# A change to a kernel

A Trainium2 kernel in raw Bass. Each change is traced through the code before it is run; then its result is given, and at the end why.

## The inputs

From the reference program:

~~~python
kernel_name = 'mk_xattn_ffn_d1_seqx_r8_e438d3'
~~~

The reference program's inputs, by name, type and shape:

~~~text
x: float32 [64, 64, 128]
ctx_1024: float32 [64, 64, 128]
mask_BxS2_ff1: float32 [64, 64]
L0_xattn_Wq: float32 [128, 128]
L0_xattn_bq: float32 [128]
L0_xattn_Wk: float32 [128, 128]
L0_xattn_bk: float32 [128]
L0_xattn_Wv: float32 [128, 128]
L0_xattn_bv: float32 [128]
L0_xattn_Wo: float32 [128, 128]
L0_xattn_bo: float32 [128]
L0_ffn_gate_w: float32 [128, 8]
L0_ffn_c_fc: float32 [8, 128, 512]
L0_ffn_fc_bias: float32 [8, 1, 512]
L0_ffn_c_proj: float32 [8, 512, 128]
L0_ffn_proj_bias: float32 [8, 1, 128]
~~~

## The kernel

This version passes the check below. Parts that the changes do not touch are left out, as marked.

~~~python
from contextlib import ExitStack
import concourse.bass as bass
import numpy as np
from concourse import mybir
F32 = mybir.dt.float32
F32R = mybir.dt.float32r
BF16 = mybir.dt.bfloat16
I32 = mybir.dt.int32
U32 = mybir.dt.uint32
ALU = mybir.AluOpType
ACT = mybir.ActivationFunctionType
AX = mybir.AxisListType
P = 128
TG = 4
NOWHERE = 1.0e6
EPS = 1e-5
def wait_before(engine, sem, value, met):
    if not isinstance(value, int):
        value = engine.compute_val(value)
    engine.wait_ge(met, 1)
    engine.wait_ge(sem, value)
def wait_later(engine, sem, value):
    if not isinstance(value, int) or value > 0:
        engine.wait_ge(sem, value)
class Chain:
    def __init__(self, engine, sem, per, turn):
        self.engine, self.sem, self.per, self.base, self.k = engine, sem, per, turn * per, 0
    def step(self, instruction):
        self.k += 1
        instruction.then_inc(self.sem, 1)
        self.engine.wait_ge(self.sem, self.base + self.k)
    def mark(self, instruction):
        self.k += 1
        instruction.then_inc(self.sem, 1)
    def end(self):
        assert self.k == self.per, (self.k, self.per)
def xattn_moe(nc, x, ctx_in, mask, wq, bq, wk, bk, wv, bv, wo, bo, gate_w, c_fc, fc_bias, c_proj, proj_bias, out):
    B, S, D = x.shape
    E, _, HID = c_fc.shape
    N = B * S
    H, DH = 16, D // 16
    PAIRS = H // 2
    GROUPS = N // (TG * P)
    TILES = N // P
    BG = TG * P // S
    TOK = TG * P
    CAP = int(1.25 * N * 2 / E)
    J = CAP // P
    SURE = 8
    HC = HID // P
    LINE = 2 * N
    ROW = D + 3
    SCALE = float(np.float32(1.0) / np.sqrt(np.float32(DH)))
    LOOPS = (GROUPS - 2) // 2
# ... lines 55 to 58 left out
    lines = nc.dram_tensor("lines", [E * LINE, ROW], F32, kind="Internal").ap()
    lines_fill = lines.rearrange("(e l) r -> e l r", e=E)[:, N:N + CAP, :].rearrange("e (p j) r -> p e (j r)", p=P)
    out_rows = out.rearrange("b s d -> (b s) d")
    with ExitStack() as stack:
        def sb(name, shape, dt=F32):
            return stack.enter_context(nc.sbuf_tensor(name, shape, dt))
        def sem(name):
            return stack.enter_context(nc.semaphore(name))
        bank = [stack.enter_context(nc.psum_tensor(f"bank{i}", [P, 512], F32)) for i in range(8)]
# ... lines 68 to 71 left out
        before = sb("before", [P, P], BF16)
# ... lines 73 to 93 left out
        mask_p = sb("mask_p", [B, 3, S], BF16)
        fc_b = sb("fc_b", [P, E * HC])
        fc_e = [sb(f"fc_e{i}", [P, HC]) for i in range(2)]
        pj_b = sb("pj_b", [P, E, D])
        res = sb("res", [P, TILES, D])
# ... lines 99 to 142 left out
        fc_s = [sb(f"fc_s{i}", [P, HID]) for i in range(2)]
        pj_s = [sb(f"pj_s{i}", [P, HC, D]) for i in range(2)]
        xsT = [[sb(f"xsT{i}_{part}", [P, CAP], F32R) for part in ("high", "low")] for i in range(2)]
        fc_r = [[sb(f"fc_r{i}_{part}", [P, HID], F32R) for part in ("high", "low")] for i in range(2)]
        hT = sb("hT", [P, HC, CAP])
        y_s = [k_blk[0][:, 0:3, :].rearrange("p a b -> p (a b)")[:, 0:CAP].rearrange("p (j d) -> p j d", d=D),
               k_blk[0][:, 4:7, :].rearrange("p a b -> p (a b)")[:, 0:CAP].rearrange("p (j d) -> p j d", d=D)]
        y_at = [sb(f"y_at{i}", [P, J], I32) for i in range(2)]
# ... lines 151 to 153 left out
        names = """bo_loaded gate_loaded w_loaded wk_loaded small_loaded x_loaded0 x_loaded ctx_loaded0 ctx_loaded1 k_placed0 k_placed1 mask_placed stats_done ones_made
            consts_made fill_made filled setup v_bias_done out_bias_done heads_made inverted ln1_step rstd1_half rstd1_done rstd2_half centred
            xn_done xT_done cT_done k_done q_done v_done attn_done x2T_done logits_done ranks_done bias_done ffn_loaded keys_cleared0 keys_cleared1 values_cleared
            xT_copied cT_copied k_copied q_copied v_copied x2T_copied biased
# ... lines 158 to 160 left out
            window_step long_step long_done start_done xs_loaded0 xs_loaded1 fc_loaded0 fc_loaded1 pj_loaded0 pj_loaded1
            xsT_done xsT_step xsT_split fc_step fc_split up_done gelu_done down_done slot_step y_done y_step y_scattered0 y_scattered1
            stored""".split()
        s = {n: sem(n) for n in names}
        x_loaded0, ln1_step = s["x_loaded0"], s["ln1_step"]
        ctx_loaded, k_placed = [s["ctx_loaded0"], s["ctx_loaded1"]], [s["k_placed0"], s["k_placed1"]]
        scattered, xs_loaded = [s["scattered0"], s["scattered1"]], [s["xs_loaded0"], s["xs_loaded1"]]
        fc_loaded, pj_loaded = [s["fc_loaded0"], s["fc_loaded1"]], [s["pj_loaded0"], s["pj_loaded1"]]
        piece_loaded = [sem(f"piece_loaded{i}") for i in range(2)]
        y_scattered = [s["y_scattered0"], s["y_scattered1"]]
        AHEAD = 2
        LN1_STEPS, LN2_STEPS, ROUTE_STEPS, PLACE_STEPS, WINDOW_STEPS, SLOT_STEPS = 7, 8, 11, 7, 6, 6
        MIDDLE = dict(logits=0, choose=1, exp_gap=2, cT=0, xT=1, k=1, q=2, join1=2, attn=3, v=4, ranks=2, place=3, residual=5,
                      join0=6, normalise2=6, x2T=7)
        LAST = dict(logits=0, choose=1, exp_gap=2, ranks=1, place=2, join1=1, attn=2, residual=4, normalise2=6, x2T=7,
                    join0=6)
        def groups(engine, body):
            body(0, 0, 0, True, False)
            body(1, 0, 1, False, False)
            with engine.Fori(1, GROUPS // 2 - 1) as i:
                body(2 * i, i, 0, False, False)
                body(2 * i + 1, i, 1, False, False)
            body(GROUPS - 2, GROUPS // 2 - 1, 0, False, False)
            body(GROUPS - 1, GROUPS // 2 - 1, 1, False, True)
        def experts(engine, body):
            body(0, 0, 0, False)
            body(1, 0, 1, False)
            with engine.Fori(1, E // 2 - 1) as i:
                body(2 * i, i, 0, False)
                body(2 * i + 1, i, 1, False)
            body(E - 2, E // 2 - 1, 0, False)
            body(E - 1, E // 2 - 1, 1, True)
        block = stack.enter_context(nc.Block())
        @block.sync
        def _(sp):
            def load_ctx(g, par):
                sp.dma_start(ctx_s[par][:, :, :], ctx_v[:, bass.ds(g * TG, TG), :]).then_inc(ctx_loaded[par], 16)
            def store_residual(g):
                wait_before(sp, s["res_done"], g + 1, s["consts_made"])
                sp.dma_start(out_v[:, bass.ds(g * TG, TG), :], res[:, bass.ds(g * TG, TG), :]).then_inc(s["stored"], 16)
            def place_keys(g, par):
                wait_before(sp, s["k_copied"], g + 1, s["consts_made"])
                for pair in range(PAIRS):
                    r = slice(2 * DH * pair, 2 * DH * (pair + 1))
                    sp.dma_start(k_blk[par][r, pair, :], kT[r, :]).then_inc(k_placed[par], 16)
            load_ctx(0, 0)
# ... lines 207 to 211 left out
            load_ctx(1, 1)
            sp.wait_ge(s["consts_made"], 1)
            sp.wait_ge(s["keys_cleared0"], 1)
            place_keys(0, 0)
# ... lines 216 to 220 left out
            def body(g, half, par, first, last):
                if not (last or first):
                    wait_before(sp, s["cT_done"], g, s["consts_made"])
                    load_ctx(g + 1, 1 - par)
                if not last:
                    if not first:
                        wait_before(sp, s["scores_done"], BG * g, s["consts_made"])
                    place_keys(g + 1, 1 - par)
                if not first:
                    store_residual(g - 1)
            groups(sp, body)
            store_residual(GROUPS - 1)
            def load_weights(e, par):
                sp.dma_start(fc_s[par][:, :], c_fc.rearrange("e d h -> d e h")[:, bass.ds(e, 1), :].rearrange("d e h -> d (e h)")
                             ).then_inc(fc_loaded[par], 16)
                sp.dma_start(pj_s[par][:, :, :], c_proj.rearrange("e (c p) d -> p e c d", p=P)[:, bass.ds(e, 1), :, :]
                             .rearrange("p e c d -> p (e c) d")).then_inc(pj_loaded[par], 16)
            def window_start(e):
                return sp.value_load(start_i[0:1, bass.ds(e, 1)], min_val=0, max_val=E * LINE - CAP)
            def load_window(par, start):
                sp.dma_start(xs[par][:, :, :], lines[bass.ds(start, CAP), :].rearrange("(j p) r -> p j r", p=P)
                             ).then_inc(xs_loaded[par], 16)
            load_weights(0, 0)
            load_weights(1, 1)
            sp.wait_ge(s["start_done"], 1)
            starts = [window_start(e) for e in range(2)]
            for par in range(2):
                sp.wait_ge(scattered[par], 16 * 2 * TG * GROUPS // 2)
            for i, (j0, j1) in enumerate(((0, 4), (4, 8), (8, J))):
                sp.dma_start(xs[0][:, j0:j1, :], lines[bass.ds(starts[0], CAP), :].rearrange("(j p) r -> p j r", p=P)[:, j0:j1, :]
                             ).then_inc(s["xs_loaded0"] if i == 2 else piece_loaded[i], 16)
            load_window(1, starts[1])
            with sp.Fori(0, E // 2 - 1) as i:
                for par in range(2):
                    e = 2 * i + par
                    wait_before(sp, s["down_done"], J * (e + 1), s["consts_made"])
                    load_weights(e + 2, par)
                    wait_before(sp, s["slot_step"], SLOT_STEPS * (e + 1), s["consts_made"])
                    wait_before(sp, s["xsT_done"], 3 * (e + 1), s["consts_made"])
                    load_window(par, window_start(e + 2))
            sp.wait_ge(s["stored"], 16 * GROUPS)
        @block.gpsimd
        def _(pool):
            pool.memset(ident[:, :], 0.0).then_inc(s["consts_made"], 1)
            pool.memset(before[:, :], 1.0).then_inc(s["consts_made"], 1)
            pool.wait_ge(s["consts_made"], 2)
            pool.affine_select(out=ident[:, :], in_=ident[:, :], compare_op=ALU.not_equal, fill=1.0, base=0,
                               pattern=[[-1, P]], channel_multiplier=1).then_inc(s["consts_made"], 1)
            pool.affine_select(out=before[:, :], in_=before[:, :], compare_op=ALU.is_gt, fill=0.0, base=0,
                               pattern=[[1, P]], channel_multiplier=-1).then_inc(s["consts_made"], 1)
            pool.memset(eps_t[:, :], EPS)
            pool.memset(minus_t[:, :], -1.0)
            pool.memset(half_t[:, :], -0.5).then_inc(s["consts_made"], 1)
            pool.wait_ge(s["consts_made"], 5)
            def rstd(variance, half, out_, n, gate, done):
                pool.tensor_tensor(half, variance, eps_t[:, 0:n], ALU.add).then_inc(s["rstd1_half"], 1)
                pool.wait_ge(s["rstd1_half"], gate)
                pool.tensor_tensor(out_, half, half_t[:, 0:n], ALU.pow).then_inc(done, 1)
            def normalise1(g, par, loop=True):
                wait_later(pool, s["xT_done"], g - 1)
                x_g = res[:, bass.ds(g * TG, TG), :]
                m, q = (a[:, bass.ds(g * TG, TG)].rearrange("p (t b) -> p t b", b=1).to_broadcast([P, TG, D]) for a in (mean1, rstd1))
                pool.tensor_tensor(xn[par][:, :, :], x_g, m, ALU.subtract).then_inc(s["centred"], 1)
                pool.wait_ge(s["centred"], g)
                pool.tensor_tensor(xn[par][:, :, :], xn[par][:, :, :], q, ALU.mult).then_inc(s["xn_done"], 1)
            def bias_residual(g, read=False):
                if not read:
                    wait_before(pool, s["centred"], g, s["consts_made"])
                r = res[:, bass.ds(g * TG, TG), :]
                pool.tensor_tensor(r, r, out_bias[:, :].rearrange("p (a d) -> p a d", a=1).to_broadcast([P, TG, D]), ALU.add).then_inc(s["biased"], 1)
# ... lines 291 to 303 left out
            pool.memset(sign[:, 0, :], -1.0)
            pool.memset(sign[:, 1, :], 1.0).then_inc(s["consts_made"], 1)
            pool.wait_ge(s["setup"], 4)
            for i in range(3):
# ... lines 308 to 315 left out
            normalise1(1, 1)
            def route(g, half, par, tiles=range(TG)):
                wait_before(pool, s["place_step"], PLACE_STEPS * (g + 1), s["consts_made"])
                for t in tiles:
                    for k in range(2):
                        pool.indirect_dma_start(
                            lines, bass.IndirectOffsetOnAxis(ap=rows_at[par][:, t, k:k + 1], axis=0), row[par][:, t, :], None,
                            bounds_check=E * LINE - 1, oob_is_err=False).then_inc(scattered[par], 16)
            def power2(g):
                pool.wait_ge(s["ln2_step"], LN2_STEPS * (g + 1))
                wait_later(pool, s["row_done"], g)
                pool.tensor_tensor(rstd2[:, 2, :], aggr2[:, :, 0], minus_t[:, :], ALU.mult)
                rstd(aggr2[:, :, 1], rstd2[:, 0, :], rstd2[:, 1, :], TG, g + 3, s["rstd2_half"])
                pool.wait_ge(s["rstd2_half"], g + 1)
                pool.tensor_tensor(rstd2[:, 3, :], rstd2[:, 1, :], rstd2[:, 2, :], ALU.mult).then_inc(s["rstd2_done"], 1)
# ... lines 331 to 337 left out
            def body(g, half, par, first, last):
                at = LAST if last else MIDDLE
                for b in range(BG):
                    n = BG * g + b
                    spread(n, b)
                    if TG <= b < (BG - 2 if last else BG) and not (isinstance(g, int) and g < 2):
                        route(g - 2, half - 1, par, (b - TG,))
                    if not (isinstance(g, int) and g + 2 >= GROUPS):
                        if b == 0:
                            normalise1(g + 2, par)
                        if b == 1:
                            if first:
                                pool.wait_ge(s["out_bias_done"], 2)
                            bias_residual(g + 2)
                    if first and b == 2:
                        pool.wait_ge(s["xn_done"], 1)
                        bias_residual(0, True)
                    if first and b == 3:
                        bias_residual(1)
                    if isinstance(g, int) and g == 1 and b == BG - 1:
                        pool.wait_ge(s["filled"], 16 * E)
                    if b == at["residual"] and not first:
                        power2(g - 1)
            groups(pool, body)
            route(GROUPS - 3, 0, 1, range(TG - 2, TG))
            power2(GROUPS - 1)
            route(GROUPS - 2, 0, 0)
            route(GROUPS - 1, 0, 1)
            def scatter(e, half, par, last):
                pool.wait_ge(s["slot_step"], SLOT_STEPS * (e + 1))
                wait_later(pool, y_scattered[1 - par], 16 * J * (half + par))
                for j in range(J):
                    if j % 4 == 0:
                        wait_before(pool, s["y_done"], 3 * e + j // 4 + 1, s["consts_made"])
                    pool.indirect_dma_start(
                        out_rows, bass.IndirectOffsetOnAxis(ap=y_at[par][:, j:j + 1], axis=0), y_s[par][:, j, :], None,
                        bounds_check=N - 1, oob_is_err=False, compute_op=ALU.add).then_inc(y_scattered[par], 16)
            pool.wait_ge(s["stored"], 16 * GROUPS)
            experts(pool, scatter)
            for par in range(2):
                pool.wait_ge(y_scattered[par], 16 * J * E // 2)
        @block.scalar
        def _(act):
            for i, b_ in enumerate((bq, bk, bv)):
                act.dma_start(cols[:, i:i + 1], b_.rearrange("(p a) -> p a", a=1)).then_inc(s["small_loaded"], 16)
            act.dma_start(mask_in[:, :], mask).then_inc(s["small_loaded"], 16)
            def copy(dst, src, done, **bias):
                act.activation(dst, src, ACT.Identity, **bias).then_inc(done, 1)
            def copy_cT(g):
                act.wait_ge(s["cT_done"], g + 1)
                wait_later(act, s["v_done"], g)
                copy(cT[:, :], misc_a[:, :], s["cT_copied"])
            def copy_xT(g):
                act.wait_ge(s["xT_done"], g + 1)
                wait_later(act, s["q_done"], g)
                copy(xT[:, :], misc_b[:, :], s["xT_copied"])
            def copy_k(g, half, par):
                act.wait_ge(s["k_done"], g + 1)
                wait_later(act, k_placed[1 - par], 16 * PAIRS * (half if par == 0 else half + 1))
                copy(kT[:, :], misc_a[:, :], s["k_copied"], bias=cols[:, 1:2])
            def copy_q(g, par):
                act.wait_ge(s["q_done"], g + 1)
                for h2 in range(2):
                    copy(q_blk[par][:, :, h2, :], misc_a[:, :].rearrange("p (b q) -> p b q", b=BG), s["q_copied"],
                         bias=q_bias[:, h2:h2 + 1], scale=q_scale[:, h2:h2 + 1])
            def copy_v(g, par):
                act.wait_ge(s["v_done"], g + 1)
                for pp in range(2):
                    r = slice(S * pp, S * (pp + 1))
                    copy(v_blk[par][r, :, :, pp, :].rearrange("k b j c -> k (b j) c"),
                         misc_a[r, :].rearrange("k (a c) -> k a c", c=2 * DH), s["v_copied"])
            def exp(n, k):
                act.wait_ge(s["shifted"], n + 1)
                act.activation(probs[k % 4][:, :, :], probs[k % 4][:, :, :], ACT.Exp).then_inc(s["exp_done"], 1)
            def copy_probsT(n, b, first):
                act.wait_ge(s["probsT_done"], n + 1)
                if not (first and b < 2):
                    act.wait_ge(s["heads_done"], n - 1)
                copy(pT[b % 2][:, :], pt_bank[:, :], s["probsT_copied"])
            def copy_recipT(quad, first):
                act.wait_ge(s["heads_done"], 4 * (quad + 1))
                if not first:
                    act.wait_ge(s["o_scaled"], quad)
                copy(rT[:, :], r_bank[:, :], s["recipT_copied"])
            def copy_x2T(g):
                act.wait_ge(s["x2T_done"], g + 1)
                wait_later(act, s["logits_done"], g)
                copy(x2T[:, :], misc_a[:, :], s["x2T_copied"])
# ... lines 426 to 432 left out
            def exp_gap(g):
                act.wait_ge(s["chosen_done"], g + 1)
                act.activation(gap[:, 1, :], gap[:, 0, :], ACT.Exp).then_inc(s["gap_exp"], 1)
# ... lines 436 to 447 left out
            def body(g, half, par, first, last):
                for b in range(BG):
                    n = BG * g + b
                    at = LAST if last else MIDDLE
                    if b == 1 and not first:
                        copy_recipT(2 * g - 1, False)
                    if b == 5:
                        copy_recipT(2 * g, first)
                    copy_probsT(n, b, first)
                    if b == at["exp_gap"] and not (isinstance(g, int) and g < 2):
                        exp_gap(g - 2)
                    if not (last and b >= BG - AHEAD):
                        exp(n + AHEAD, b + AHEAD)
                    if not last:
                        if b == at["cT"]:
                            copy_cT(g + 1)
                        if b == at["xT"]:
                            copy_xT(g + 1)
                        if b == at["k"]:
                            copy_k(g + 1, half if par == 0 else half + 1, 1 - par)
                        if b == at["q"]:
                            copy_q(g + 1, 1 - par)
                        if b == at["v"]:
                            copy_v(g + 1, 1 - par)
                    if not first:
                        if b == at["normalise2"]:
                            normalise2(g - 1, half if par == 1 else half - 1, 1 - par)
                        if b == at["x2T"]:
                            copy_x2T(g - 1)
# ... lines 477 to 483 left out
            def gelus(e, half, par, last):
                act.wait_ge(s["bias_done"], e + 1)
                for i in range(3):
                    a, b = 512 * i, min(512 * (i + 1), CAP)
                    for c in range(HC):
                        act.wait_ge(s["up_done"], 3 * HC * e + HC * i + c + 1)
                        act.activation(hT[:, c, a:b], bank[c][:, 0:b - a], ACT.Gelu,
                                       bias=fc_e[par][:, c:c + 1]).then_inc(s["gelu_done"], 1)
            experts(act, gelus)
        @block.vector
        def _(dve):
# ... lines 495 to 516 left out
            last.then_inc(s["xn_done"], 1)
            dve.wait_ge(s["consts_made"], 5)
            v.reduce_sum(q_scale[:, :], ident[:, :].rearrange("p (a h d) -> p h a d", h=2, d=DH), AX.XY).then_inc(s["out_bias_done"], 1)
            dve.wait_ge(s["out_bias_done"], 1)
# ... lines 521 to 545 left out
            def top_of(n, k):
                dve.wait_ge(s["scores_done"], n + 1)
                sc = score_bank[k % 2][:, :].rearrange("p (a k) -> p a k", k=S)
                v.reduce_max(top[:, k % 4, :], sc, AX.X).then_inc(s["top_done"], 1)
# ... lines 550 to 556 left out
            def sums(n, k):
                dve.wait_ge(s["exp_done"], n + 1)
                v.reduce_sum(total[:, k % 4, :], probs[k % 4][:, :, :], AX.X).then_inc(s["sum_step"], 1)
            def invert(n, k):
                dve.wait_ge(s["sum_step"], n + 1)
                v.reciprocal(recip[:, k % 4, :], total[:, k % 4, :]).then_inc(s["inverted"], 1)
            def scale_heads(quad, q2):
                dve.wait_ge(s["recipT_copied"], quad + 1)
                v.tensor_tensor(o_mul[q2][:, :, :, :].rearrange("p b h q -> p (b h q)"), o_bank[q2][:, :], rT[:, :], ALU.mult).then_inc(s["o_scaled"], 1)
            def join_heads(quad, par, q2):
                dve.wait_ge(s["o_scaled"], quad + 1)
                v.tensor_tensor(oT[par][:, q2 * 256:(q2 + 1) * 256].rearrange("p (b q) -> p b q", b=4),
                                o_mul[q2][:, :, 0, :], o_mul[q2][:, :, 1, :], ALU.add).then_inc(s["o_joined"], 1)
            def residual(g):
                dve.wait_ge(s["attn_done"], g + 2)
                dve.wait_ge(s["biased"], g + 1)
                r = res[:, bass.ds(g * TG, TG), :]
                v.tensor_tensor(r, misc_b[:, :].rearrange("p (t d) -> p t d", t=TG), r, ALU.add).then_inc(s["res_done"], 1)
            def statistics(g):
                wait_before(dve, s["res_done"], g + 1, s["setup"])
                for t in range(TG):
                    v.bn_stats(stats2[:, t, :], res[:, bass.ds(g * TG + t, 1), :].rearrange("p a d -> p (a d)")).then_inc(s["ln2_step"], 1)
            def mean_variance(g):
                wait_before(dve, s["ln2_step"], LN2_STEPS * g + TG, s["setup"])
                for t in range(TG):
                    v.bn_aggr(aggr2[:, t, :], stats2[:, t, :]).then_inc(s["ln2_step"], 1)
            def read_logits(g):
                dve.wait_ge(s["logits_done"], g + 1)
                v.tensor_copy(logits[:, :, :].rearrange("p t e -> p (t e)"), misc_b[:, 0:TG * E]).then_inc(s["route_step"], 1)
            def best_logits(g):
                wait_before(dve, s["route_step"], ROUTE_STEPS * g + 1, s["setup"])
                for t in range(TG):
                    v.max(best[:, t, :], logits[:, t, :]).then_inc(s["route_step"], 1)
            def best_experts(g):
                wait_before(dve, s["route_step"], ROUTE_STEPS * g + 1 + TG, s["setup"])
                for t in range(TG):
                    v.max_index(best_at[:, t, :], best[:, t, :], logits[:, t, :]).then_inc(s["route_step"], 1)
# ... lines 594 to 601 left out
            def sign_choice(g):
                dve.wait_ge(s["route_step"], ROUTE_STEPS * g + 2 + 2 * TG)
                v.tensor_tensor(signed[:, :, :, :].rearrange("p t k e -> p t (k e)"), chosen[:, :, :, :].rearrange("p t k e -> p t (k e)"),
                                sign[:, :, :].rearrange("p k e -> p (k e)").rearrange("p (a c) -> p a c", a=1).to_broadcast([P, TG, 2 * E]),
                                ALU.mult).then_inc(s["route_step"], 1)
# ... lines 607 to 614 left out
            def rows_of_choice(g):
                v.tensor_tensor(place[:, :, :, :], place[:, :, :, :], chosen[:, :, :, :], ALU.mult).then_inc(s["place_step"], 1)
            def sum_rows(g):
                dve.wait_ge(s["place_step"], PLACE_STEPS * g + 3)
                v.reduce_sum(place_f[:, :, :], place[:, :, :, :], AX.X).then_inc(s["place_step"], 1)
                dve.wait_ge(s["gap_exp"], g + 1)
                v.tensor_scalar(gap[:, 2, :], gap[:, 1, :], 1.0, None, ALU.add).then_inc(s["place_step"], 1)
            def first_weight(g, par):
                dve.wait_ge(s["place_step"], PLACE_STEPS * g + 5)
                v.tensor_copy(rows_at[par][:, :, :], place_f[:, :, :])
                v.reciprocal(row[par][:, :, D], gap[:, 2, :]).then_inc(s["place_step"], 1)
            def second_weight(g, par):
                dve.wait_ge(s["place_step"], PLACE_STEPS * g + 6)
                v.tensor_copy(row[par][:, :, D + 2], number[:, bass.ds(g * TG, TG)])
                v.tensor_tensor(row[par][:, :, D + 1], row[par][:, :, D], gap[:, 1, :], ALU.mult).then_inc(s["place_step"], 1)
            def residual_at_once(g):
                residual(g)
                statistics(g)
                mean_variance(g)
            def choose_at_once(g):
                read_logits(g)
                best_logits(g)
                best_experts(g)
                choose(g)
                sign_choice(g)
            def place_at_once(g, par, ranks=misc_b):
                rows_by_expert(g, ranks)
                rows_of_choice(g)
                sum_rows(g)
                first_weight(g, par)
                second_weight(g, par)
# ... lines 646 to 651 left out
            def body(g, half, par, first, last):
                for b in range(BG):
                    n = BG * g + b
                    at = LAST if last else MIDDLE
                    more = not (last and b >= BG - AHEAD)
                    late = not (isinstance(g, int) and g < 2)
                    chain = {} if last else dict(choose=at["choose"] + 1, place=at["place"] + 1, residual=at["residual"])
                    choosing = late and b == chain.get("choose")
                    placing = late and b == chain.get("place")
                    adding = not first and b == chain.get("residual")
                    if more:
                        top_of(n + AHEAD, b + AHEAD)
                    if b == at["join1"] + 1 and not first:
                        join_heads(2 * g - 1, 1 - par, 1)
                    if b == at["join0"] + 1:
                        join_heads(2 * g, par, 0)
                    if adding:
                        residual(g - 1)
                    if choosing:
                        best_logits(g - 2)
                    if placing:
                        rows_of_choice(g - 2)
                    sums(n, b)
                    if adding:
                        statistics(g - 1)
                    if choosing:
                        best_experts(g - 2)
                    if placing:
                        sum_rows(g - 2)
                    if more:
                        shift(n + AHEAD, b + AHEAD)
                    if adding:
                        mean_variance(g - 1)
                    if choosing:
                        choose(g - 2)
                    if placing:
                        first_weight(g - 2, par)
                    invert(n, b)
                    if choosing:
                        sign_choice(g - 2)
                    if placing:
                        second_weight(g - 2, par)
                    if b == at["choose"] and late:
                        if last:
                            choose_at_once(g - 2)
                        else:
                            read_logits(g - 2)
                    if b == at["place"] and late:
                        if last:
                            place_at_once(g - 2, par)
                        else:
                            rows_by_expert(g - 2)
                    if b == at["join1"] and not first:
                        scale_heads(2 * g - 1, 1)
                    if b == at["join0"]:
                        scale_heads(2 * g, 0)
                    if last and b == at["residual"]:
                        residual_at_once(g - 1)
            groups(dve, body)
# ... lines 711 to 730 left out
            lch = Chain(dve, s["long_step"], 3, 0)
            lch.step(v.tensor_scalar(is_long[:, :], n_all[:, :], float(SURE * P), None, ALU.is_gt))
            lch.step(v.tensor_tensor(is_long[:, :], is_long[:, :], long_bit[:, :], ALU.mult))
            lch.step(v.reduce_sum(long_f[:, :], is_long[:, :], AX.X))
            lch.end()
            v.tensor_copy(long_i[:, :], long_f[:, :]).then_inc(s["long_done"], 1)
            def split_weights(e, half, par):
                high, low = (part[:, :] for part in fc_r[par])
                dve.wait_ge(fc_loaded[par], 16 * (half + 1))
                v.tensor_copy(high, fc_s[par][:, :]).then_inc(s["fc_step"], 1)
                v.tensor_copy(fc_e[par][:, :], fc_b[:, bass.ds(e * HC, HC)]).then_inc(s["bias_done"], 1)
                dve.wait_ge(s["fc_step"], e + 1)
                v.tensor_tensor(low, fc_s[par][:, :], high, ALU.subtract).then_inc(s["fc_split"], 1)
            def split_tokens(e, par, i):
                a, b = 512 * i, min(512 * (i + 1), CAP)
                high, low = (part[:, a:b] for part in xsT[par])
                dve.wait_ge(s["xsT_done"], 3 * e + i + 1)
                wait_later(dve, s["up_done"], 3 * HC * (e - 1))
                v.tensor_copy(high, bank[4 + i % 2][:, 0:b - a]).then_inc(s["xsT_step"], 1)
                dve.wait_ge(s["xsT_step"], 3 * e + i + 1)
                v.tensor_tensor(low, bank[4 + i % 2][:, 0:b - a], high, ALU.subtract).then_inc(s["xsT_split"], 1)
            def weigh(e, par, i):
                j0, j1 = 4 * i, min(4 * i + 4, J)
                n = j1 - j0
                dve.wait_ge(s["down_done"], J * e + j1)
                v.tensor_tensor(y_s[par][:, j0:j1, :], bank[6 + i % 2][:, 0:n * D].rearrange("p (j d) -> p j d", j=n),
                                pj_b[:, bass.ds(e, 1), :].to_broadcast([P, n, D]), ALU.add).then_inc(s["y_step"], 1)
                dve.wait_ge(s["y_step"], 3 * e + i + 1)
                v.tensor_tensor(y_s[par][:, j0:j1, :], y_s[par][:, j0:j1, :],
                                slot_w[par][:, j0:j1].rearrange("p (j a) -> p j a", a=1).to_broadcast([P, n, D]), ALU.mult).then_inc(s["y_done"], 1)
            def weigh_slots(e, half, par):
                wait_later(dve, y_scattered[par], 16 * J * half)
                if isinstance(e, int) and e == 0:
                    for piece in piece_loaded:
                        dve.wait_ge(piece, 16)
                dve.wait_ge(xs_loaded[par], 16 * (half + 1))
                w0, w1, num = (xs[par][:, :, D + i] for i in range(3))
                sel, diff, none = (slot_t[:, i, :] for i in range(3))
                ch = Chain(dve, s["slot_step"], SLOT_STEPS, e)
                ch.mark(v.tensor_scalar(sel, slot[:, :], n_first[:, bass.ds(e, 1)], None, ALU.is_lt))
                ch.mark(v.tensor_scalar(none, slot[:, :], n_all[:, bass.ds(e, 1)], NOWHERE, ALU.is_ge, ALU.mult))
                ch.step(v.tensor_tensor(diff, w0, w1, ALU.subtract))
                ch.step(v.tensor_tensor(diff, diff, sel, ALU.mult))
                ch.mark(v.tensor_tensor(slot_w[par][:, :], diff, w1, ALU.add))
                ch.mark(v.tensor_tensor(y_at[par][:, :], num, none, ALU.add))
                dve.wait_ge(s["slot_step"], ch.base + SLOT_STEPS)
                ch.end()
            def expert(e, half, par, last):
                weigh_slots(e, half, par)
                if not last:
                    nh = half if par == 0 else half + 1
                    split_weights(e + 1, nh, 1 - par)
                    split_tokens(e + 1, 1 - par, 0)
                    split_tokens(e + 1, 1 - par, 1)
                weigh(e, par, 0)
                if not last:
                    split_tokens(e + 1, 1 - par, 2)
                weigh(e, par, 1)
                weigh(e, par, 2)
            dve.wait_ge(s["ffn_loaded"], 32)
            split_weights(0, 0, 0)
            for i in range(3):
                split_tokens(0, 0, i)
            experts(dve, expert)
        @block.tensor
        def _(pe):
            mm = nc.tensor.matmul
            def transposed(dst, src, done):
                for t in range(TG):
                    last = nc.tensor.transpose(dst[:, t * P:(t + 1) * P], src[:, t, 0:D], ident[:, :])
                last.then_inc(done, 1)
            def task_cT(g, par, ctx_count):
                pe.wait_ge(ctx_loaded[par], 16 * ctx_count)
                transposed(misc_a, ctx_s[par], s["cT_done"])
            def task_xT(g, par):
                pe.wait_ge(s["xn_done"], g + 1)
                transposed(misc_b, xn[par], s["xT_done"])
            def task_k(g):
                pe.wait_ge(s["cT_copied"], g + 1)
                mm(misc_a[:, :], wk_s, cT[:, :], start=True, stop=True).then_inc(s["k_done"], 1)
            def task_q(g):
                pe.wait_ge(s["xT_copied"], g + 1)
                pe.wait_ge(s["k_copied"], g + 1)
                mm(misc_a[:, :], wq_s, xT[:, :], start=True, stop=True).then_inc(s["q_done"], 1)
            def task_v(g):
                pe.wait_ge(s["q_copied"], 2 * (g + 1))
                w = wv_s.rearrange("p (j a c) -> p j a c", a=2, c=2 * DH)
                for b in range(BG):
                    for pp in range(2):
                        last = mm(misc_a[S * pp:S * (pp + 1), b * S:(b + 1) * S].rearrange("k (j c) -> k j c", j=TG),
                                  cT[:, b * S:(b + 1) * S], w[:, :, pp, :], start=True, stop=True)
                last.then_inc(s["v_done"], 1)
            def task_attn(g, par):
                pe.wait_ge(s["o_joined"], 2 * (g + 1))
                for t in range(TG):
                    last = mm(misc_b[:, t * D:(t + 1) * D], oT[par][:, t * P:(t + 1) * P], wo_s, start=True, stop=True)
                last.then_inc(s["attn_done"], 1)
            def task_x2T(g, par):
                pe.wait_ge(s["row_done"], g + 1)
                transposed(misc_a, row[par], s["x2T_done"])
            def task_logits(g):
                pe.wait_ge(s["x2T_copied"], g + 1)
                pe.wait_ge(s["res_done"], g + 1)
                for t in range(TG):
                    for h in range(2):
                        last = mm(misc_b[S * h:S * (h + 1), t * E:(t + 1) * E], x2T[:, t * P + S * h:t * P + S * (h + 1)], gate_s[:, :],
                                  start=True, stop=True)
                last.then_inc(s["logits_done"], 1)
            def task_ranks(g, into=misc_b):
                pe.wait_ge(s["route_step"], ROUTE_STEPS * (g + 1))
                c = 2 * E
                sg = signed[:, :, :, :].rearrange("p t k e -> p (t k e)")
                mm(into[:, 0:TG * c], before[:, :], sg, start=True, stop=False, skip_group_check=True)
                for d in range(1, TG):
                    mm(into[:, d * c:TG * c], all_ones[:, :], sg[:, 0:(TG - d) * c], start=False, stop=False, skip_group_check=True)
                for t in range(TG):
                    last = mm(into[:, TG * c:(TG + 1) * c], all_ones[:, :], sg[:, t * c:(t + 1) * c],
                              start=False, stop=t == TG - 1, skip_group_check=True)
                last.then_inc(s["ranks_done"], 1)
            def scores(n, b, par):
                wait_later(pe, s["shifted"], n - 1)
                m = mask_rows[:, bass.ds(n, 1), :].to_broadcast([P, PAIRS, S])
                bank_ = score_bank[b % 2][:, :].rearrange("p (a k) -> p a k", k=S)
                mm(bank_, three_ones[:, :], m, start=True, stop=False)
                mm(bank_, q_blk[par][:, b, :, :].rearrange("p h q -> p (h q)"), k_blk[par][:, :, b * S:(b + 1) * S],
                   start=False, stop=True).then_inc(s["scores_done"], 1)
            def group_placed(half, par):
                pe.wait_ge(s["q_copied"], 2 * (2 * half + par + 1))
                pe.wait_ge(k_placed[par], 16 * PAIRS * (half + 1))
            def transpose_probs(n, b, first):
                pe.wait_ge(s["exp_done"], n + 1)
                if not (first and b == 0):
                    pe.wait_ge(s["probsT_copied"], n)
                for j in range(4):
# ... lines 865 to 867 left out
            def heads(n, b, par, quad):
# ... lines 869 to 873 left out
                for j in range(4):
                    mm(into[32 * j:32 * (j + 1), q * P:(q + 1) * P], v_blk[par][:, b, j, :, :].rearrange("k a c -> k (a c)"),
                       pT[b % 2][:, j * P:(j + 1) * P], start=True, stop=True)
                pe.wait_ge(s["recip_done"], n + 1)
                nc.tensor.transpose(r_bank[:, q * P:(q + 1) * P], recip_rows[b % 2][:, :, :, :].rearrange("p a h c -> p (a h c)"),
                                    ident[:, :]).then_inc(s["heads_done"], 1)
            pe.wait_ge(s["consts_made"], 5)
            task_cT(0, 0, 1)
            pe.wait_ge(s["wk_loaded"], 16)
# ... lines 883 to 892 left out
            pe.wait_ge(s["small_loaded"], 16 * 4)
            mm(misc_b[:, 0:D], cols[:, 2:3].to_broadcast([P, P]), wo_s, start=True, stop=True).then_inc(s["attn_done"], 1)
            scores(AHEAD, AHEAD, 0)
            pe.wait_ge(s["gate_loaded"], 16)
            def body(g, half, par, first, last):
                nh, np_ = (half, 1) if par == 0 else (half + 1, 0)
                for b in range(BG):
                    n = BG * g + b
                    if b < BG - AHEAD - 1:
                        scores(n + AHEAD + 1, b + AHEAD + 1, par)
                    elif not last:
                        if b == BG - AHEAD - 1:
                            group_placed(nh, np_)
                        scores(n + AHEAD + 1, b + AHEAD + 1 - BG, np_)
                    transpose_probs(n, b, first)
                    if b == 0:
                        if not first:
                            heads(n - 1, BG - 1, 1 - par, None)
                    else:
                        heads(n - 1, b - 1, par, 2 * g + (b - 1) // 4)
                    at = LAST if last else MIDDLE
                    late = not (isinstance(g, int) and g < 2)
                    if b == at["logits"] and late:
                        task_logits(g - 2)
                    if not last:
                        if b == at["cT"]:
                            pe.wait_ge(s["v_copied"], 2 * (g + 1))
                            wait_later(pe, s["x2T_copied"], g - 1)
                            task_cT(g + 1, 1 - par, nh + 1)
                        if b == at["xT"]:
                            if first:
                                pe.wait_ge(s["out_bias_done"], 2)
                            wait_later(pe, s["route_step"], ROUTE_STEPS * (g - 2) + 1)
                            task_xT(g + 1, 1 - par)
                        if b == at["k"]:
                            task_k(g + 1)
                        if b == at["q"]:
                            task_q(g + 1)
                        if b == at["v"]:
                            task_v(g + 1)
                    if b == at["ranks"] and late:
                        if not last:
                            pe.wait_ge(s["xT_copied"], g + 2)
                        task_ranks(g - 2)
                    if b == at["attn"] and not first:
                        if not last:
                            pe.wait_ge(s["xT_copied"], g + 2)
                        wait_later(pe, s["place_step"], PLACE_STEPS * (g - 2) + 2)
                        task_attn(g - 1, 1 - par)
                    if b == at["x2T"] and not first:
                        pe.wait_ge(s["v_copied"], 2 * (g + 1) if last else 2 * (g + 2))
                        task_x2T(g - 1, 1 - par)
            groups(pe, body)
# ... lines 946 to 952 left out
            task_logits(g)
            task_ranks(g)
            def slots_T(e, half, par, i):
                if isinstance(e, int) and e == 0 and i < 2:
                    pe.wait_ge(piece_loaded[i], 16)
                else:
                    pe.wait_ge(xs_loaded[par], 16 * (half + 1))
                wait_later(pe, s["xsT_split"], 3 * e + (1 if i == 2 else 0))
                for j in range(4 * i, min(4 * i + 4, J)):
                    last = nc.tensor.transpose(bank[4 + i % 2][:, (j - 4 * i) * P:(j - 4 * i + 1) * P], xs[par][:, j, 0:D], ident[:, :])
                last.then_inc(s["xsT_done"], 1)
            def up(e, par, i):
                a, b = 512 * i, min(512 * (i + 1), CAP)
                if i == 0:
                    pe.wait_ge(s["fc_split"], e + 1)
                pe.wait_ge(s["xsT_split"], 3 * e + i + 1)
                for c in range(HC):
                    wait_later(pe, s["gelu_done"], 3 * HC * e + HC * (i - 1) + c + 1)
                    for k, (w, t) in enumerate(((0, 0), (0, 1), (1, 0))):
                        last = mm(bank[c][:, 0:b - a], fc_r[par][w][:, c * P:(c + 1) * P], xsT[par][t][:, a:b], start=k == 0, stop=k == 2)
                    last.then_inc(s["up_done"], 1)
            def down(e, par, i):
                pe.wait_ge(s["gelu_done"], 3 * HC * e + HC * (i + 1))
                if i == 0:
                    wait_later(pe, s["y_step"], 3 * e)
                if i == 2:
                    pe.wait_ge(s["y_step"], 3 * e + 1)
                for j in range(4 * i, min(4 * i + 4, J)):
                    for c in range(HC):
                        last = mm(bank[6 + i % 2][:, (j % 4) * D:(j % 4 + 1) * D], hT[:, c, j * P:(j + 1) * P], pj_s[par][:, c, :],
                                  start=c == 0, stop=c == HC - 1)
                    last.then_inc(s["down_done"], 1)
            def nothing(into, done, count):
                for k in range(count):
                    mm(into[:, 0:8], all_ones[:, :], all_ones[:, 0:8], start=True, stop=True).then_inc(done, 1)
            def up_rest(e, par):
                with pe.If((long_experts >> e) & 1):
                    up(e, par, 2)
                with pe.Else():
                    pe.wait_ge(s["gelu_done"], 3 * HC * e + 2 * HC)
                    nothing(bank[HC - 1], s["up_done"], HC)
            def down_rest(e, par):
                with pe.If((long_experts >> e) & 1):
                    down(e, par, 2)
                with pe.Else():
                    pe.wait_ge(s["gelu_done"], 3 * HC * (e + 1))
                    pe.wait_ge(s["y_step"], 3 * e + 1)
                    nothing(bank[6], s["down_done"], J - SURE)
            def expert(e, half, par, last):
                nh = half if par == 0 else half + 1
                up(e, par, 0)
                up(e, par, 1)
                if not last:
                    slots_T(e + 1, nh, 1 - par, 0)
                    slots_T(e + 1, nh, 1 - par, 1)
                up_rest(e, par)
                pe.wait_ge(pj_loaded[par], 16 * (half + 1))
                down(e, par, 0)
                if not last:
                    slots_T(e + 1, nh, 1 - par, 2)
                down(e, par, 1)
                down_rest(e, par)
            for i in range(3):
                slots_T(0, 0, 0, i)
            pe.wait_ge(s["long_done"], 1)
            long_experts = pe.value_load(long_i[0:1, 0:1], min_val=0, max_val=2 ** E - 1)
            experts(pe, expert)
_INS = ["x", "ctx_1024", "mask_BxS2_ff1", "L0_xattn_Wq", "L0_xattn_bq", "L0_xattn_Wk", "L0_xattn_bk", "L0_xattn_Wv",
        "L0_xattn_bv", "L0_xattn_Wo", "L0_xattn_bo", "L0_ffn_gate_w", "L0_ffn_c_fc", "L0_ffn_fc_bias",
        "L0_ffn_c_proj", "L0_ffn_proj_bias"]
def kernel(**inputs):
    import concourse.bacc as bacc
    from concourse.bass_utils import run_bass_kernel_spmd
    nc = bacc.Bacc("TRN2", target_bir_lowering=False, num_devices=1)
    arrays, args = {}, []
    for name in _INS:
        a = np.ascontiguousarray(inputs[name])
        if name == "L0_ffn_fc_bias":
            e, _, h = a.shape
            a = np.ascontiguousarray(a.reshape(e * (h // P), P).T)
        arrays[f"in_{name}"] = a
        args.append(nc.dram_tensor(f"in_{name}", a.shape, mybir.dt.from_np(a.dtype), kind="ExternalInput").ap())
    shape = inputs["x"].shape
    args.append(nc.dram_tensor("out_x", shape, F32, kind="ExternalOutput").ap())
# ... lines 1037 to 1040 left out
~~~

## The check

Each version is built for the chip and then run in the instruction-level simulator with its race detector on. The run must end, and the outputs must be finite and agree with the reference within bounds. A version can fail by a data race, a semaphore race, a deadlock, NaN or inf, wrong values, a read of memory that it has not written, or a refusal by the build. The simulator fills memory that was never written with NaN and refuses most reads of bytes that still belong to an earlier tile.

## Change 1, to the kernel above

~~~diff
--- before.py
+++ after.py
@@ -182,6 +182,8 @@
                 body(2 * i + 1, i, 1, False, False)
             body(GROUPS - 2, GROUPS // 2 - 1, 0, False, False)
             body(GROUPS - 1, GROUPS // 2 - 1, 1, False, True)
+        PARTS = ((range(0, 4), 6), (range(4, SURE), 7), (range(SURE, J), 6))
+        LAST_PARTS = ((range(0, 1), 6), (range(1, 2), 7), (range(2, 4), 4), (range(4, 6), 5), (range(6, SURE), 0), (range(SURE, J), 1))
         def experts(engine, body):
             body(0, 0, 0, False)
             body(1, 0, 1, False)
@@ -253,11 +255,11 @@
             with sp.Fori(0, E // 2 - 1) as i:
                 for par in range(2):
                     e = 2 * i + par
-                    wait_before(sp, s["down_done"], J * (e + 1), s["consts_made"])
-                    load_weights(e + 2, par)
                     wait_before(sp, s["slot_step"], SLOT_STEPS * (e + 1), s["consts_made"])
                     wait_before(sp, s["xsT_done"], 3 * (e + 1), s["consts_made"])
                     load_window(par, window_start(e + 2))
+                    wait_before(sp, s["down_done"], J * (e + 1), s["consts_made"])
+                    load_weights(e + 2, par)
             sp.wait_ge(s["stored"], 16 * GROUPS)
         @block.gpsimd
         def _(pool):
@@ -366,9 +368,10 @@
             def scatter(e, half, par, last):
                 pool.wait_ge(s["slot_step"], SLOT_STEPS * (e + 1))
                 wait_later(pool, y_scattered[1 - par], 16 * J * (half + par))
+                begins = [tiles[0] for tiles, _ in (LAST_PARTS if last else PARTS)]
                 for j in range(J):
-                    if j % 4 == 0:
-                        wait_before(pool, s["y_done"], 3 * e + j // 4 + 1, s["consts_made"])
+                    if j in begins:
+                        wait_before(pool, s["y_done"], 3 * e + begins.index(j) + 1, s["consts_made"])
                     pool.indirect_dma_start(
                         out_rows, bass.IndirectOffsetOnAxis(ap=y_at[par][:, j:j + 1], axis=0), y_s[par][:, j, :], None,
                         bounds_check=N - 1, oob_is_err=False, compute_op=ALU.add).then_inc(y_scattered[par], 16)
@@ -749,13 +752,13 @@
                 v.tensor_copy(high, bank[4 + i % 2][:, 0:b - a]).then_inc(s["xsT_step"], 1)
                 dve.wait_ge(s["xsT_step"], 3 * e + i + 1)
                 v.tensor_tensor(low, bank[4 + i % 2][:, 0:b - a], high, ALU.subtract).then_inc(s["xsT_split"], 1)
-            def weigh(e, par, i):
-                j0, j1 = 4 * i, min(4 * i + 4, J)
-                n = j1 - j0
+            def weigh(e, par, k, tiles, in_bank):
+                j0, n = tiles[0], len(tiles)
+                j1 = j0 + n
                 dve.wait_ge(s["down_done"], J * e + j1)
-                v.tensor_tensor(y_s[par][:, j0:j1, :], bank[6 + i % 2][:, 0:n * D].rearrange("p (j d) -> p j d", j=n),
+                v.tensor_tensor(y_s[par][:, j0:j1, :], bank[in_bank][:, 0:n * D].rearrange("p (j d) -> p j d", j=n),
                                 pj_b[:, bass.ds(e, 1), :].to_broadcast([P, n, D]), ALU.add).then_inc(s["y_step"], 1)
-                dve.wait_ge(s["y_step"], 3 * e + i + 1)
+                dve.wait_ge(s["y_step"], 3 * e + k + 1)
                 v.tensor_tensor(y_s[par][:, j0:j1, :], y_s[par][:, j0:j1, :],
                                 slot_w[par][:, j0:j1].rearrange("p (j a) -> p j a", a=1).to_broadcast([P, n, D]), ALU.mult).then_inc(s["y_done"], 1)
             def weigh_slots(e, half, par):
@@ -782,11 +785,10 @@
                     split_weights(e + 1, nh, 1 - par)
                     split_tokens(e + 1, 1 - par, 0)
                     split_tokens(e + 1, 1 - par, 1)
-                weigh(e, par, 0)
-                if not last:
-                    split_tokens(e + 1, 1 - par, 2)
-                weigh(e, par, 1)
-                weigh(e, par, 2)
+                for k, (tiles, in_bank) in enumerate(LAST_PARTS if last else PARTS):
+                    weigh(e, par, k, tiles, in_bank)
+                    if k == 0 and not last:
+                        split_tokens(e + 1, 1 - par, 2)
             dve.wait_ge(s["ffn_loaded"], 32)
             split_weights(0, 0, 0)
             for i in range(3):
@@ -971,17 +973,23 @@
                     for k, (w, t) in enumerate(((0, 0), (0, 1), (1, 0))):
                         last = mm(bank[c][:, 0:b - a], fc_r[par][w][:, c * P:(c + 1) * P], xsT[par][t][:, a:b], start=k == 0, stop=k == 2)
                     last.then_inc(s["up_done"], 1)
-            def down(e, par, i):
-                pe.wait_ge(s["gelu_done"], 3 * HC * e + HC * (i + 1))
-                if i == 0:
+            def down_banks(e, k, last):
+                if not last and k == 2:
+                    pe.wait_ge(s["y_step"], 3 * e + 1)
+                elif k == 0:
                     wait_later(pe, s["y_step"], 3 * e)
-                if i == 2:
-                    pe.wait_ge(s["y_step"], 3 * e + 1)
-                for j in range(4 * i, min(4 * i + 4, J)):
+                elif k >= 4:
+                    pe.wait_ge(s["gelu_done"], 3 * HC * (e + 1))
+            def down(e, par, k, last):
+                tiles, in_bank = (LAST_PARTS if last else PARTS)[k]
+                pe.wait_ge(s["gelu_done"], 3 * HC * e + HC * (tiles[0] // 4 + 1))
+                down_banks(e, k, last)
+                for j in tiles:
+                    d = (j - tiles[0]) * D
                     for c in range(HC):
-                        last = mm(bank[6 + i % 2][:, (j % 4) * D:(j % 4 + 1) * D], hT[:, c, j * P:(j + 1) * P], pj_s[par][:, c, :],
-                                  start=c == 0, stop=c == HC - 1)
-                    last.then_inc(s["down_done"], 1)
+                        last_mm = mm(bank[in_bank][:, d:d + D], hT[:, c, j * P:(j + 1) * P], pj_s[par][:, c, :],
+                                     start=c == 0, stop=c == HC - 1)
+                    last_mm.then_inc(s["down_done"], 1)
             def nothing(into, done, count):
                 for k in range(count):
                     mm(into[:, 0:8], all_ones[:, :], all_ones[:, 0:8], start=True, stop=True).then_inc(done, 1)
@@ -991,13 +999,14 @@
                 with pe.Else():
                     pe.wait_ge(s["gelu_done"], 3 * HC * e + 2 * HC)
                     nothing(bank[HC - 1], s["up_done"], HC)
-            def down_rest(e, par):
+            def down_rest(e, par, last):
+                k = len(LAST_PARTS if last else PARTS) - 1
                 with pe.If((long_experts >> e) & 1):
-                    down(e, par, 2)
+                    down(e, par, k, last)
                 with pe.Else():
                     pe.wait_ge(s["gelu_done"], 3 * HC * (e + 1))
-                    pe.wait_ge(s["y_step"], 3 * e + 1)
-                    nothing(bank[6], s["down_done"], J - SURE)
+                    down_banks(e, k, last)
+                    nothing(bank[(LAST_PARTS if last else PARTS)[k][1]], s["down_done"], J - SURE)
             def expert(e, half, par, last):
                 nh = half if par == 0 else half + 1
                 up(e, par, 0)
@@ -1007,11 +1016,11 @@
                     slots_T(e + 1, nh, 1 - par, 1)
                 up_rest(e, par)
                 pe.wait_ge(pj_loaded[par], 16 * (half + 1))
-                down(e, par, 0)
-                if not last:
-                    slots_T(e + 1, nh, 1 - par, 2)
-                down(e, par, 1)
-                down_rest(e, par)
+                for k in range(len(LAST_PARTS if last else PARTS) - 1):
+                    down(e, par, k, last)
+                    if k == 0 and not last:
+                        slots_T(e + 1, nh, 1 - par, 2)
+                down_rest(e, par, last)
             for i in range(3):
                 slots_T(0, 0, 0, i)
             pe.wait_ge(s["long_done"], 1)
~~~

### Trace

1. The hunks, in order.
   - Hunk 1 adds the tables `PARTS` (three parts, banks 6, 7, 6) and `LAST_PARTS` (six parts, banks 6, 7, 4, 5, 0, 1).
   - Hunk 2 (SP loop) puts the `slot_step` and `xsT_done` waits and `load_window` ahead of the `down_done` wait and `load_weights`. It touches `xs`, `fc_s`, `pj_s`.
   - Hunk 3 (`scatter`) takes its `y_done` waits from the first tile of each part.
   - Hunk 4 gives `weigh` a tile range and a bank. It touches `y_s`, `y_step`, `y_done`.
   - Hunk 5 loops DVE `expert` over the parts, with `split_tokens(.., 2)` after part 0.
   - Hunk 6 adds `down_banks` and rewrites `down`.
   - Hunk 7 rewrites `down_rest`.
   - Hunk 8 loops PE `expert` over all parts but the last.

2. Shapes. `bank` holds 512 fp32 columns, and the third piece ends at `min(1536, CAP)`, so J lies above 8 and at most 12. HC is at most 4, because `bank[c]` must not reach banks 4 and 5. J = 10 serves as the example. PARTS then covers tiles 0-3, 4-7, 8-9, and LAST_PARTS covers 0, 1, 2-3, 4-5, 6-7, 8-9. Each tile appears once. The widest part is four tiles of D = 128 columns, one bank; a J of 11 or 12 would still fit.

3. SP order, first trip e = 0, par = 0. `load_window(0, window_start(2))` now needs only `slot_step` >= 6 and `xsT_done` >= 3. Who still reads `xs[0]` then? `weigh_slots(0)` reads `w0`, `w1`, `num`, and its sixth increment comes from the `y_at` add, the last reader. `slots_T(0, .., i)` reads the token columns, and its third increment ends those reads. Both readers are covered without `down_done`.
   Last trip, e = 4: `slot_step` >= 30, `xsT_done` >= 15, the same two readers. The window's only source is `lines`, whose scatters were awaited before the loop.

4. Can the earlier load confuse `xs_loaded[par]`? The waiters for 16*(half+1) are DVE in `weigh_slots(e)` and PE in `slots_T(e)`. The load for e+2 is issued only after values that both engines post past those waits. The preceding load has therefore reached its full count before a new increment can arrive, and no two loads share the semaphore in flight. The Trainium skill's DMA page warns about exactly that sharing; it does not occur here.

5. Weights: `load_weights(e + 2, par)` stays behind `down_done` >= J*(e+1). `pj_s[par]` is read by `down(e)`. `fc_s[par]` is read by `split_weights(e)`, which `up(e)` awaits through `fc_split`. Could the new order form a cycle? Window e+2 needs `slots_T(e)` and `weigh_slots(e)`. The latter needs the scatters of e-2 and window e. Neither needs weights e+2. Weights e+2 need down e, which needs weights e. Next comes par 1: window 3 waits behind `down_done` >= J, while `slots_T(3)` runs in PE expert 2, after down 0. None of these edges points forwards in e; down e also needs window e+1 and weights e+1, which SP issues before it waits for down e.

6. Ordinary experts. PE k = 0 waits `y_step` >= 3e, k = 1 adds nothing, k = 2 waits 3e+1 before reusing bank 6. `tiles[0] // 4 + 1` gives 1, 2, 3, as the old `i + 1` did. DVE runs weigh 0, split 2, weigh 1, weigh 2 as before. The Else arm waits `y_step` >= 3e+1 through `down_banks(e, 2, False)` and writes bank 6. These experts are unchanged.

7. Last expert, e = E-1, gelu counts. For tile starts 0, 1, 2, 4, 6, 8 the wait is `3*HC*e + HC*` 1, 1, 1, 2, 2, 3. Tiles 2-3 read `hT` columns 256-511, in piece 0. Tiles 4-7 read columns 512-1023, in piece 1. Tiles 8-9 are in piece 2. Each wait covers its columns.

8. Banks 6 and 7, k = 0 and 1: `wait_later(pe, s["y_step"], 3 * e)` covers all three adds of E-2, the last readers of both.

9. Bank 4, k = 2: `down_banks` issues no wait. Its earlier DVE reader is `split_tokens(E-1, 2)`, whose `xsT_split` 3e+3 is awaited only by `up(e, par, 2)`. If the expert is short, the Else arm skips that wait. Is the bank free then? In DVE `expert(E-2)`, split 2 follows weigh 0 and precedes weigh 1 and weigh 2. The wait at k = 0 for `y_step` >= 3(E-1) needs the adds of weigh 1 and weigh 2. The skill's TensorE page calls the DVE queue strict FIFO, and its VectorE page says the next op does not start until the pipe empties. The `low` subtract has therefore read bank 4 before those adds finish. PE issues k = 0 before k = 2, so the bank is free on both arms.

10. Bank 5, k = 3: the last reader is `split_tokens(E-1, 1)`. `up(e, par, 1)` waits `xsT_split` >= 3e+2 on both arms. No `slots_T` follows in the last expert.

11. Banks 0 and 1, k = 4 and 5: ACT reads them as GELU input. `down_banks` falls through to `elif k >= 4` and waits `gelu_done` >= 3*HC*(e+1), every GELU of the expert. Can that count arrive? GELU needs `up_done` and `bias_done`, the latter posted by DVE in `split_weights` ahead of the `fc_split` that `up` awaits, and `up_rest` precedes `down` on PE in either arm. ACT holds nothing in these banks afterwards.

12. Short last expert: `nothing(bank[1], .., J - SURE)` posts two increments after the same gelu wait. DVE then reads bank 1 columns 0-255. Were they written? `up(e, .., 0)` and `up(e, .., 1)` wrote columns 0-511 of bank 1, so the values are finite. `none` adds at least NOWHERE to the index of slots at or past `n_all`, and `oob_is_err=False` drops them. The tail tiles scatter nothing.

13. Does any PE write meet a DVE read in one bank during the last expert? Six parts use six distinct banks. DVE reads each only after `down_done` >= J*e+j1, with j1 = 1, 2, 4, 6, 8, 10. Once a part's count is posted, PE never returns to its bank. A pending piece-2 GELU touches banks 0 to HC-1, while DVE is at most in 6, 7, 4 or 5 until all GELUs are done. The collision rule by bank holds.

14. Counts. DVE waits `y_step` 3e+k+1 for k = 0..5, each met by its own add. The pool waits `y_done` 3e+1 to 3e+6 at j = 0, 1, 2, 4, 6, 8, matching the six multiplies. Nobody waits on these semaphores for a later expert. `y_scattered` still receives J increments of 16 per expert. Different tiles occupy disjoint slices of `y_s`, so a scatter of one does not meet the multiply of another.

15. Names: `last_mm` avoids clobbering the new `last` argument, and `up` keeps its own local `last`. Each tile is a closed start/stop chain before the next begins in its bank, so clearing bits loses no open sum. Operands keep their engines and memories; no tensor is added.

16. Weighing. The lines named as partly left out do not decide the expert phase. The riskiest new access is the part 2 write of bank 4 on the short arm, closed by `wait_later(pe, s["y_step"], 3 * e)` at k = 0 together with DVE program order. The earlier window load is closed by its two waits. The forecast is that the version passes.

Verdict before the run: it passes the check (chance of passing: 93 in 100).

### Result

The version passed the check.

## Why change 1 passed

A near version failed with a data race:

~~~text
PsumBankConflict: PSUM bank conflict (core 0): PE WRITE(bank0) and the earlier Activation READ(bank0) both use PSUM bank 0, partitions 0-31, and nothing orders them: the earlier instruction is Activation instruction #348 and engine PE is only synchronized with Activation instructions through #347.
Prior Instruction I-1990 : ACT Activation wait:S[up_done]>=93 out=[dt.float32@hT_set+1024:[[5120, 128], [1, 256]]] in=[dt.float32@bank0_set:[[512, 128], [1, 256]], dt.float32@fc_e1_set:[[4, 128], [1, 1]], 1, 0] func=ActivationFunctionType.Gelu  update:S[gelu_done]++1
[cut]
~~~

From that version to this one:

~~~diff
--- before.py
+++ after.py
@@ -979,4 +979,6 @@
                 elif k == 0:
                     wait_later(pe, s["y_step"], 3 * e)
+                elif k >= 4:
+                    pe.wait_ge(s["gelu_done"], 3 * HC * (e + 1))
             def down(e, par, k, last):
                 tiles, in_bank = (LAST_PARTS if last else PARTS)[k]
~~~

The easiest place to break is `LAST_PARTS` entry four, `(range(6, SURE), 0)`, which sends the down product of tiles 6 and 7 into bank 0, a bank ACT reads as GELU input. The shared wait in `down` gives only `HC * (6 // 4 + 1)`, two pieces of GELUs.

The near message fixes the numbers. A row of 5120 in `hT_set` with a 256-column third piece at offset 1024 gives HC = 4, CAP = 1280, J = 10. `up_done` >= 93 is 12*7 + 8 + 0 + 1, so E = 8 and the reader is piece 2, c = 0 of expert 7. Without the `elif`, PE at k = 4 waits for `gelu_done` >= 84 + 8 = 92, while that GELU posts the 93rd count. The message says the same: PE is synchronized through #347, and the reader is #348.

The passing version adds `elif k >= 4:` with `pe.wait_ge(s["gelu_done"], 3 * HC * (e + 1))`, which is 96. All piece-2 GELUs have then finished before bank 0 is written. For k = 5 the wait in `down` is already 84 + 12 = 96, so the added line decides k = 4 only.

The deciding rule, that two engines need an order on one PSUM bank and partition quadrant, comes from the message and the Trainium skill's PSUM page.

The trace in hindsight. The forecast was right. Step 11 decided it, with step 7's count of two pieces for tile start 6; it did not state that k = 5 already had the full count. The near run confirms J = 10, and its failure shows that this wait is needed.
Step 9 is false where it says "the next op does not start until the pipe empties": the VectorE page adds "A next op that is not held starts earlier". Its conclusion still has strict FIFO and the later y_step adds behind it; the passing run reports no conflict on bank 4, which settles nothing about the chip. The remaining numbers recount correctly. Step 12 leans on `n_all`, whose making is left out.

To carry over. When a matmul output moves into a bank that another engine reads as input for an earlier stage, count the last read of that bank and compare it with the wait before the first new write, since a wait sized for the operand's data can fall short by one read.
